# A change to a kernel

A Trainium2 kernel in Tile. Each change is traced through the code before it is run; then its result is given, and at the end why.

## The inputs

From the reference program:

~~~python
kernel_name = 'mk_prb_d1_jaxref_r4_2f3741'
_drawn_inputs = setup_inputs
def setup_inputs(seed: int=0):
    np.random.seed(seed)
    _w = jnp.asarray
    def _L0_attn_setup():
        import jax, jax.numpy as jnp
        import numpy as np
        B, N, C, H = (8, 1024, 256, 16)
        D = C // H
        EPS = 1e-12
        def _l2norm(x):
            n = jnp.sqrt(jnp.sum(x * x, axis=-1, keepdims=True))
            return x / jnp.maximum(n, EPS)
        key = jax.random.key(seed)
        ks = jax.random.split(key, 5)
        return {'x': jax.random.normal(ks[0], (B, N, C), dtype=jnp.float32), 'qkv_w': jax.random.normal(ks[1], (C, 3 * C), dtype=jnp.float32) * 0.02, 'qkv_b': jax.random.normal(ks[2], (3 * C,), dtype=jnp.float32) * 0.02, 'proj_w': jax.random.normal(ks[3], (C, C), dtype=jnp.float32) * 0.02, 'proj_b': jax.random.normal(ks[4], (C,), dtype=jnp.float32) * 0.02}
    _L0_attn_in = _L0_attn_setup()
    def _L0_ffn_setup():
        import jax, jax.numpy as jnp
        import numpy as np
        HIDDEN = 256
        INTER = 1024
        key = jax.random.key(seed)
        k1, k2, k3, k4, k5 = jax.random.split(key, 5)
        hidden_states = jax.random.normal(k1, (4, 512, HIDDEN), dtype=jnp.float32)
        W1 = jax.random.normal(k2, (HIDDEN, INTER), dtype=jnp.float32) * (1.0 / np.sqrt(HIDDEN))
        b1 = jax.random.normal(k3, (INTER,), dtype=jnp.float32) * 0.02
        W2 = jax.random.normal(k4, (INTER, HIDDEN), dtype=jnp.float32) * (1.0 / np.sqrt(INTER))
        b2 = jax.random.normal(k5, (HIDDEN,), dtype=jnp.float32) * 0.02
        return {'hidden_states': hidden_states, 'W1': W1, 'b1': b1, 'W2': W2, 'b2': b2}
    _L0_ffn_in = _L0_ffn_setup()
    _d = {'L0_attn_x': _L0_attn_in['x'], 'L0_attn_qkv_w': _L0_attn_in['qkv_w'], 'L0_attn_qkv_b': _L0_attn_in['qkv_b'], 'L0_attn_proj_w': _L0_attn_in['proj_w'], 'L0_attn_proj_b': _L0_attn_in['proj_b'], 'L0_ffn_W1': _L0_ffn_in['W1'], 'L0_ffn_b1': _L0_ffn_in['b1'], 'L0_ffn_W2': _L0_ffn_in['W2'], 'L0_ffn_b2': _L0_ffn_in['b2']}
    _x0 = _d['L0_attn_x']
    _d['L0_attn_x'] = jax.random.normal(jax.random.fold_in(jax.random.key(seed), 1), (8, 1024, 256), dtype=_x0.dtype)
    del _x0
    return _d
def setup_inputs(seed=0):
    import zlib
    import numpy as np
    out = dict(_drawn_inputs(seed))
    spreads = {}
    factors = {'L0_attn_proj_b': 6.418, 'L0_ffn_b1': 8.0, 'L0_ffn_b2': 6.418}
    for name, (base, spread) in spreads.items():
        noise = np.random.default_rng([zlib.crc32(name.encode()), seed]).standard_normal(out[name].shape)
        drawn = base * np.exp(spread * noise) if base else spread * noise
        out[name] = jnp.asarray(drawn.astype(out[name].dtype))
    for name, factor in factors.items():
        out[name] = (out[name] * factor).astype(out[name].dtype)
    return out
~~~

## The kernel

This version passes the check below.

~~~python
from contextlib import ExitStack
import concourse.bass as bass
import concourse.tile as tile
from concourse import mybir
from concourse.bass import ts
from concourse.masks import make_identity
from concourse._compat import with_exitstack
F32 = mybir.dt.float32
AF = mybir.ActivationFunctionType
ALU = mybir.AluOpType
AX = mybir.AxisListType
@with_exitstack
def kernel_body(
    ctx: ExitStack,
    tc: tile.TileContext,
    x: bass.AP,
    qkv_w: bass.AP,
    qkv_b: bass.AP,
    proj_w: bass.AP,
    proj_b: bass.AP,
    w1: bass.AP,
    b1: bass.AP,
    w2: bass.AP,
    b2: bass.AP,
    out: bass.AP,
):
    nc = tc.nc
    P = 128
    B, N, C = x.shape
    H, D = 16, 16
    assert H * D == C
    INTER = w1.shape[1]
    NT = N // P
    HT = NT // 2
    HN = N // 2
    KC = C // P
    FC = INTER // P
    G = P // D
    S = 32
    R = P // S
    NP, HP = NT // 2, HT // 2
    LN_EPS = 1e-5
    L2_EPS = 1e-12
    const = ctx.enter_context(tc.tile_pool(name="const", bufs=1))
    xpool = ctx.enter_context(tc.tile_pool(name="xpool", bufs=3))
    big = ctx.enter_context(tc.tile_pool(name="big", bufs=2))
    one = ctx.enter_context(tc.tile_pool(name="one", bufs=1))
    work = ctx.enter_context(tc.tile_pool(name="work", bufs=2))
    small = ctx.enter_context(tc.tile_pool(name="small", bufs=4))
    psum = ctx.enter_context(tc.tile_pool(name="psum", bufs=7, space=bass.MemoryType.PSUM))
    ps_mix = ctx.enter_context(tc.tile_pool(name="ps_mix", bufs=1, space=bass.MemoryType.PSUM))
    x_v = x.rearrange("b (p t) c -> b p t c", t=NT)
    out_v = out.rearrange("b (p t) c -> b p t c", t=NT)
    def bank(shape, name):
        return psum.tile(shape, F32, tag="bank", name=name)
    xs, xns, xnTs, xSs, hTs, qks, qTs, mixes, Ms, hSs, outs = ({} for _ in range(11))
    def load(b, pieces=2):
        xs[b] = xpool.tile([P, NT, C], F32, tag="x", name=f"x_{b}")
        for h in range(pieces):
            part = ts(h, NT // pieces)
            nc.sync.dma_start(out=xs[b][:, part, :], in_=x_v[b, :, part, :])
    load(0, 4)
    wqkv_sb = const.tile([P, KC, 3 * C], F32, tag="wqkv", name="wqkv_sb")
    for k in range(KC):
        nc.sync.dma_start(out=wqkv_sb[:, k, :], in_=qkv_w[ts(k, P), :])
    qkvb_sb = const.tile([P, 3 * C], F32, tag="qkvb", name="qkvb_sb")
    nc.sync.dma_start(out=qkvb_sb, in_=qkv_b.partition_broadcast(P))
    b1_rows = one.tile([FC, P], F32, tag="gT", name="b1_rows")
    nc.sync.dma_start(out=b1_rows, in_=b1.rearrange("(k p) -> k p", p=P))
    w1_sb = const.tile([P, KC, INTER], F32, tag="w1", name="w1_sb")
    for k in range(KC):
        nc.sync.dma_start(out=w1_sb[:, k, :], in_=w1[ts(k, P), :])
    load(1)
    projw_sb = const.tile([P, KC, C], F32, tag="projw", name="projw_sb")
    nc.sync.dma_start(out=projw_sb, in_=proj_w.rearrange("(k p) f -> p k f", p=P))
    w2_sb = const.tile([P, FC, C], F32, tag="w2", name="w2_sb")
    obsum = const.tile([P, C], F32, tag="obsum", name="obsum")
    def load_rest():
        ob_sb = one.tile([P, 2, C], F32, tag="ksum", name="ob_sb")
        nc.sync.dma_start(out=ob_sb[:, 0, :], in_=proj_b.partition_broadcast(P))
        nc.sync.dma_start(out=ob_sb[:, 1, :], in_=b2.partition_broadcast(P))
        nc.gpsimd.tensor_tensor(obsum, ob_sb[:, 0, :], ob_sb[:, 1, :], ALU.add)
        nc.sync.dma_start(out=w2_sb, in_=w2.rearrange("(k p) f -> p k f", p=P))
    ident = const.tile([P, P], F32, tag="ident", name="ident")
    make_identity(nc, ident)
    eps_sb = const.tile([P, 1], F32, tag="eps", name="eps_sb")
    nc.vector.memset(eps_sb, LN_EPS)
    blk = const.tile([P, G], F32, tag="blk", name="blk")
    nc.vector.tensor_reduce(blk, ident.rearrange("p (g d) -> p g d", d=D), AX.X, ALU.add)
    def sums_of_b(eng, blocks, t):
        b11, b12, b21, b22 = blocks
        for dst, p, q in (
            (t[0], b12, b11), (t[1], b22, t[0]), (b12, b22, b12), (t[2], b21, t[1]),
        ):
            eng.tensor_tensor(dst, p, q, ALU.subtract)
    def sums_of_a(eng, blocks, s1, s2, s4):
        a11, a12, a21, a22 = blocks
        for dst, p, q, op in (
            (s1, a21, a22, ALU.add), (s2, s1, a11, ALU.subtract),
            (a21, a11, a21, ALU.subtract), (s4, a12, s2, ALU.subtract),
        ):
            eng.tensor_tensor(dst, p, q, op)
    HM, FH, HC = INTER // 2, FC // 2, C // 2
    w1t = const.tile([P, 3, HM], F32, tag="w1t", name="w1t")
    w2t = const.tile([P, 3, FH, HC], F32, tag="w2t", name="w2t")
    def sums_of_w1():
        sums_of_b(
            nc.gpsimd, [w1_sb[:, k, ts(m, HM)] for k in range(2) for m in range(2)],
            [w1t[:, i, :] for i in range(3)],
        )
    def sums_of_w2():
        sums_of_b(
            nc.gpsimd, [w2_sb[:, ts(k, FH), ts(m, HC)] for k in range(2) for m in range(2)],
            [w2t[:, i, :, :] for i in range(3)],
        )
    def halves(tt):
        return [tt[:, k, ts(n, HP), :, :] for n in range(2) for k in range(2)]
    def sums_of_x(b):
        xSs[b] = one.tile([P, 3, HP, P, 2], F32, tag="xS", name=f"xS_{b}")
        sums_of_a(nc.gpsimd, halves(xnTs[b]), *(xSs[b][:, i] for i in range(3)))
    def norm(b, pieces=2):
        xt = xs[b]
        xn = one.tile([P, NT, C], F32, tag="xn", name=f"xn_{b}")
        xns[b] = xn
        GT = NT // pieces
        for h in range(pieces):
            st = small.tile([P, HT, 6], F32, tag="st", name=f"st_{b}_{h}")[:, :GT, :]
            mv = small.tile([P, HT, 2], F32, tag="mv", name=f"mv_{b}_{h}")[:, :GT, :]
            for i in range(GT):
                nc.vector.bn_stats(st[:, i, :], xt[:, h * GT + i, :])
            for i in range(GT):
                nc.vector.bn_aggr(mv[:, i, :], st[:, i, :])
            rstd = small.tile([P, HT], F32, tag="rstd", name=f"rstd_{b}_{h}")[:, :GT]
            nc.scalar.activation(rstd, mv[:, :, 1], AF.Sqrt, bias=eps_sb)
            nc.vector.reciprocal(rstd, rstd)
            if b > 0:
                nmr = small.tile([P, HT], F32, tag="nmr", name=f"nmr_{b}_{h}")
                nc.vector.scalar_tensor_tensor(
                    nmr, mv[:, :, 0], -1.0, rstd, ALU.mult, ALU.mult
                )
            for i in range(GT):
                t = h * GT + i
                if b > 0:
                    nc.scalar.activation(
                        xn[:, t, :], xt[:, t, :], AF.Identity,
                        bias=nmr[:, i : i + 1], scale=rstd[:, i : i + 1],
                    )
                else:
                    nc.vector.tensor_scalar(
                        xn[:, t, :], xt[:, t, :], mv[:, i, 0:1], rstd[:, i : i + 1],
                        ALU.subtract, ALU.mult,
                    )
    def residual(b):
        for h in range(2):
            xh = xs[b][:, ts(h, HT), :]
            nc.gpsimd.tensor_tensor(
                xh, xh, obsum.unsqueeze(1).to_broadcast([P, HT, C]), ALU.add
            )
    def turn_on_pe(dst, src, name):
        for h in range(2):
            for kc in range(KC):
                tp = bank([P, HT, P], f"tp{name}_{h}_{kc}")
                for i in range(HT):
                    nc.tensor.transpose(tp[:, i, :], src[:, h * HT + i, ts(kc, P)], ident)
                nc.scalar.copy(
                    dst[:, kc, ts(h, HP), :, :].rearrange("p u m w -> p u w m"),
                    tp.rearrange("p (u w) m -> p u w m", w=2),
                )
    def turn(dst, src, name):
        sq = one.tile([P, R, KC, NP, S, 2], F32, tag="turn", name=f"turn_{name}")
        src = src[:, :, 0:C].rearrange("p (u w) (k j s) -> p j k u w s", w=2, k=KC, s=S)
        for j in range(R):
            nc.vector.transpose(sq[:, j, :, :, :, :].rearrange("p k u s w -> p k u w s"), src[:, j])
        for r in range(R):
            for j in range(R):
                nc.sync.dma_start(
                    out=dst[ts(j, S), :, :, ts(r, S), :], in_=sq[ts(r, S), j, :, :, :, :]
                )
    def turn_x(b):
        xnTs[b] = big.tile([P, KC, NP, P, 2], F32, tag="xnT", name=f"xnT_{b}")
        turn(xnTs[b], xns[b], f"x_{b}")
    def project(b):
        xnT = xnTs[b]
        qk = one.tile([P, NT, 2 * C], F32, tag="qk", name=f"qk_{b}")
        qks[b] = qk
        for h in range(2):
            ss = work.tile([P, HT, 2 * H], F32, tag="ss", name=f"ss_{b}_{h}")
            for i in range(HT):
                t = h * HT + i
                pq = bank([P, 512], f"pq_{b}_{t}")
                for kc in range(KC):
                    nc.tensor.matmul(
                        pq, xnT[:, kc, t // 2, :, t % 2], wqkv_sb[:, kc, 0 : 2 * C],
                        start=(kc == 0), stop=(kc == KC - 1),
                    )
                nc.vector.tensor_tensor(qk[:, t, :], pq, qkvb_sb[:, 0 : 2 * C], ALU.add)
                sq = one.tile([P, 2 * C], F32, tag="sq", name=f"sq_{b}_{t}")
                nc.scalar.activation(sq, qk[:, t, :], AF.Square)
                nc.vector.tensor_reduce(
                    ss[:, i, :], sq.rearrange("p (g d) -> p g d", d=D), AX.X, ALU.add
                )
            nc.vector.tensor_scalar_max(ss, ss, L2_EPS * L2_EPS)
            nc.scalar.activation(ss, ss, AF.Sqrt)
            nc.vector.reciprocal(ss, ss)
            for s, eng in ((0, nc.vector), (1, nc.gpsimd)):
                part = qk[:, ts(h, HT), ts(s, C)].rearrange("p t (g d) -> p t g d", d=D)
                eng.tensor_tensor(
                    part, part,
                    ss[:, :, ts(s, H)].unsqueeze(3).to_broadcast([P, HT, H, D]), ALU.mult,
                )
    def turn_q(b):
        qTs[b] = one.tile([P, KC, NP, P, 2], F32, tag="qT", name=f"qT_{b}")
        turn(qTs[b], qks[b], f"q_{b}")
    def mix_g(b):
        qk, xn = qks[b], xns[b]
        ksum = one.tile([P, 2, C], F32, tag="ksum", name=f"ksum_{b}")
        nc.gpsimd.tensor_tensor(ksum, qk[:, 0:2, C : 2 * C], qk[:, 2:4, C : 2 * C], ALU.add)
        nc.gpsimd.tensor_tensor(ksum, ksum, qk[:, 4:6, C : 2 * C], ALU.add)
        nc.gpsimd.tensor_tensor(ksum, ksum, qk[:, 6:8, C : 2 * C], ALU.add)
        nc.gpsimd.tensor_tensor(ksum[:, 0], ksum[:, 0], ksum[:, 1], ALU.add)
        gp = ps_mix.tile([P, KC, C], F32, tag="mix", name=f"gp_{b}")
        for f in range(KC):
            for t in range(NT):
                nc.tensor.matmul(
                    gp[:, f, :], xn[:, t, ts(f, P)], qk[:, t, C : 2 * C],
                    start=(t == 0), stop=(t == NT - 1),
                )
        gT = one.tile([P, KC, C], F32, tag="gT", name=f"gT_{b}")
        nc.scalar.copy(gT, gp)
        mixes[b] = gT, ksum
    def mix_kv(b):
        gT, ksum = mixes.pop(b)
        kvp = ps_mix.tile([P, KC, P], F32, tag="mix", name=f"kvp_{b}")
        for c in range(KC):
            cols = slice(2 * C + c * P, 2 * C + (c + 1) * P)
            nc.tensor.matmul(
                kvp[:, c, :], qkvb_sb[:, cols], ksum[:, 0, ts(c, P)], start=True, stop=False
            )
            for f in range(KC):
                nc.tensor.matmul(
                    kvp[:, c, :], wqkv_sb[:, f, cols], gT[:, f, ts(c, P)],
                    start=False, stop=(f == KC - 1),
                )
        kvm = one.tile([P, KC, P], F32, tag="Mt", name=f"kvm_{b}")
        for c in range(KC):
            nc.vector.tensor_tensor(
                kvm[:, c, :].rearrange("p (g d) -> p g d", d=D),
                kvp[:, c, :].rearrange("p (g d) -> p g d", d=D),
                blk.unsqueeze(2).to_broadcast([P, G, D]), ALU.mult,
            )
        mixes[b] = kvm
    def mix_m(b):
        kvm = mixes.pop(b)
        mp = ps_mix.tile([P, KC, C], F32, tag="mix", name=f"mp_{b}")
        for c in range(KC):
            nc.tensor.matmul(mp[:, c, :], kvm[:, c, :], projw_sb[:, c, :], start=True, stop=True)
        M = one.tile([P, KC, C], F32, tag="M", name=f"M_{b}")
        Mt = one.tile([P, 3, HC], F32, tag="Mt", name=f"Mt_{b}")
        Ms[b] = M, Mt
        nc.vector.tensor_copy(M, mp)
        sums_of_b(
            nc.vector, [M[:, k, ts(m, HC)] for k in range(2) for m in range(2)],
            [Mt[:, i, :] for i in range(3)],
        )
    def hidden(b):
        xnT, xS = xnTs[b], xSs[b]
        hT = one.tile([P, FC, NP, P, 2], F32, tag="hT", name=f"hT_{b}")
        hTs[b] = hT
        a11, a12, s3, a22 = halves(xnT)
        s1, s2, s4 = (xS[:, i] for i in range(3))
        hSs[b] = hS = one.tile([P, 3, FH + 1, HP, P, 2], F32, tag="hS", name=f"hS_{b}")
        def mm(dst, lhsT, rhs, start, stop):
            nc.tensor.matmul(dst, lhsT, rhs, start=start, stop=stop, skip_group_check=True)
        def block(i, n, m):
            return hT[:, i + m * FH, ts(n, HP), :, :]
        def relu(i, n, m, src):
            fc = i + m * FH
            nc.scalar.activation(
                block(i, n, m), src, AF.Relu, bias=b1_sb[:, fc : fc + 1]
            )
        def add(dst, p, q):
            nc.vector.tensor_tensor(dst, p, q, ALU.add)
            return dst
        def tmp(name):
            pool = work if name[:2] == "u2" else one
            return pool.tile([P, HP, P, 2], F32, tag=name[:2], name=f"{name}_{b}")
        held = {}
        def first(i):
            a, c_, d = (bank([P, HP, P, 2], f"ph{s}_{b}_{i}") for s in "acd")
            lo = ts(i, P)
            mm(a, w1_sb[:, 0, lo], a11, True, False)
            u1 = tmp(f"u1_{i}")
            nc.scalar.copy(u1, a)
            mm(c_, w1t[:, 1, lo], s2, True, True)
            u2 = add(tmp(f"u2_{i}"), c_, u1)
            mm(d, w1_sb[:, 0, HM + i * P : HM + (i + 1) * P], s3, True, False)
            u3 = add(tmp(f"u3_{i}"), d, u2)
            held[i] = [a, d, u2, u3]
        def fifth(i):
            e = bank([P, HP, P, 2], f"phe_{b}_{i}")
            mm(e, w1t[:, 0, ts(i, P)], s1, True, False)
            relu(i, 1, 1, add(block(i, 1, 1), e, held[i].pop()))
            held[i].append(e)
        def last(i):
            a, d, u2, e = held.pop(i)
            lo = ts(i, P)
            mm(a, w1_sb[:, 1, lo], a12, False, True)
            relu(i, 0, 0, a)
            mm(d, w1t[:, 2, lo], a22, False, True)
            relu(i, 1, 0, add(block(i, 1, 0), d, u2))
            mm(e, w1_sb[:, 1, HM + i * P : HM + (i + 1) * P], s4, False, True)
            relu(i, 0, 1, add(block(i, 0, 1), e, u2))
            sums_of_a(
                nc.gpsimd, [block(i, n, k) for n in range(2) for k in range(2)],
                *(hS[:, s, i] for s in range(3)),
            )
        small_steps = {0: mix_kv, 2: mix_m} if b else {3: mix_g, 6: mix_kv, 8: mix_m}
        steps = [lambda: first(0), lambda: fifth(0)]
        for i in range(FH):
            if i + 1 < FH:
                steps += [lambda i=i: first(i + 1)]
            steps += [lambda i=i: last(i)]
            if i + 1 < FH:
                steps += [lambda i=i: fifth(i + 1)]
        for n, step in enumerate(steps):
            step()
            if n in small_steps:
                small_steps[n](b)
    def sums_of_q(b):
        sums_of_a(nc.gpsimd, halves(qTs[b]), *(hSs[b][:, s, FH] for s in range(3)))
    def product(dst, lhs, rhs, start, stop):
        for t in range(HT):
            for n, (l, r) in enumerate(zip(lhs, rhs)):
                nc.tensor.matmul(
                    dst[:, t, :], l[:, t // 2, :, t % 2], r,
                    start=start and t == 0 and n == 0, stop=stop and n == len(lhs) - 1,
                    skip_group_check=True,
                )
    def second(b):
        xt, hT, hS, qT, (M, Mt) = xs[b], hTs[b], hSs[b], qTs[b], Ms[b]
        a11, a12, s3, a22 = (
            [hT[:, i + k * FH, ts(n, HP), :, :] for i in range(FH)] + [qT[:, k, ts(n, HP), :, :]]
            for n in range(2) for k in range(2)
        )
        s1, s2, s4 = ([hS[:, s, i] for i in range(FH + 1)] for s in range(3))
        b11, t3, b21, b22 = (
            [w2_sb[:, i + k * FH, ts(m, HC)] for i in range(FH)] + [M[:, k, ts(m, HC)]]
            for k in range(2) for m in range(2)
        )
        t1, t2, t4 = ([w2t[:, s, i, :] for i in range(FH)] + [Mt[:, s, :]] for s in range(3))
        def xb(n, m):
            return xt[:, ts(n, HT), ts(m, HC)]
        def add(eng, dst, p, q):
            eng.tensor_tensor(dst, p, q, ALU.add)
        def tmp(name):
            pool = work if name == "u2" else one
            return pool.tile([P, HT, HC], F32, tag=name, name=f"{name}_o_{b}")
        a, c_, d, e = (bank([P, HT, HC], f"po{s}_{b}") for s in "acde")
        product(a, a11, b11, True, False)
        u1 = tmp("u1")
        nc.scalar.copy(u1, a)
        product(c_, s2, t2, True, True)
        u2 = tmp("u2")
        add(nc.vector, u2, c_, u1)
        add(nc.gpsimd, xb(0, 1), xb(0, 1), u2)
        add(nc.gpsimd, xb(1, 0), xb(1, 0), u2)
        product(d, s3, t3, True, False)
        u3 = tmp("u3")
        add(nc.vector, u3, d, u2)
        add(nc.gpsimd, xb(1, 1), xb(1, 1), u3)
        product(e, s1, t1, True, False)
        add(nc.vector, xb(1, 1), e, xb(1, 1))
        yield
        product(a, a12, b21, False, True)
        add(nc.vector, xb(0, 0), a, xb(0, 0))
        product(e, s4, b22, False, True)
        add(nc.vector, xb(0, 1), e, xb(0, 1))
        nc.sync.dma_start(out=out_v[b, :, ts(0, HT), :], in_=xt[:, ts(0, HT), :])
        product(d, a22, t4, False, True)
        add(nc.vector, xb(1, 0), d, xb(1, 0))
        nc.sync.dma_start(out=out_v[b, :, ts(1, HT), :], in_=xt[:, ts(1, HT), :])
        yield
    norm(0, 4)
    xnTs[0] = big.tile([P, KC, NP, P, 2], F32, tag="xnT", name="xnT_0")
    turn_on_pe(xnTs[0], xns[0], "x_0")
    b1_ps = bank([P, FC], "b1_ps")
    nc.tensor.transpose(b1_ps, b1_rows, ident[:FC, :FC])
    b1_sb = const.tile([P, FC], F32, tag="b1", name="b1_sb")
    nc.vector.tensor_copy(b1_sb, b1_ps)
    project(0)
    sums_of_x(0)
    sums_of_w1()
    for b in range(B):
        if b + 2 < B:
            load(b + 2)
        if b == 0:
            load_rest()
        hidden(b)
        if b == 0:
            norm(1)
            turn_x(1)
            qTs[0] = one.tile([P, KC, NP, P, 2], F32, tag="qT", name="qT_0")
            turn_on_pe(qTs[0], qks[0], "q_0")
            residual(0)
            sums_of_w2()
        else:
            turn_q(b)
        sums_of_q(b)
        if b + 1 < B:
            project(b + 1)
            sums_of_x(b + 1)
        out_parts = second(b)
        next(out_parts)
        if b + 1 < B:
            mix_g(b + 1)
        if b + 2 < B:
            norm(b + 2)
            turn_x(b + 2)
        next(out_parts)
        if b + 1 < B:
            residual(b + 1)
_INS = [
    "L0_attn_x", "L0_attn_qkv_w", "L0_attn_qkv_b", "L0_attn_proj_w", "L0_attn_proj_b",
    "L0_ffn_W1", "L0_ffn_b1", "L0_ffn_W2", "L0_ffn_b2",
]
_OUTS = [((8, 1024, 256), "float32")]
def kernel(**inputs):
    import numpy as _np
    import concourse.bacc as _bacc
    import concourse.tile as _tile
    from concourse import mybir as _mybir
    from concourse.bass_utils import run_bass_kernel_spmd as _run
    nc = _bacc.Bacc("TRN2", target_bir_lowering=False, num_devices=1)
    arrays, args = {}, []
    for name in _INS:
        a = _np.ascontiguousarray(inputs[name])
        arrays[f"in_{name}_dram"] = a
        args.append(nc.dram_tensor(f"in_{name}_dram", a.shape, _mybir.dt.from_np(a.dtype), kind="ExternalInput").ap())
    for i, (shape, dtype) in enumerate(_OUTS):
        dt = _mybir.dt.from_np(_np.dtype(dtype))
        args.append(nc.dram_tensor(f"out_{i}_dram", shape, dt, kind="ExternalOutput").ap())
    with _tile.TileContext(nc) as tc:
        kernel_body(tc, *args)
    r = _run(nc, [arrays], core_ids=[0])
    got = tuple(r.results[0][f"out_{i}_dram"] for i in range(len(_OUTS)))
    return got[0]
~~~

## The check

Each version is built for the chip and then run in the instruction-level simulator with its race detector on. The run must end, and the outputs must be finite and agree with the reference within bounds. A version can fail by a data race, a semaphore race, a deadlock, NaN or inf, wrong values, a read of memory that it has not written, or a refusal by the build. The simulator fills memory that was never written with NaN and refuses most reads of bytes that still belong to an earlier tile. Tile gives a tile its slot at its first write; tiles of one tag take their slots in the order in which the code first writes them, while other ready work may be reordered; a deadlock over slots is found when the kernel is built.

## Change 1, to the kernel above

~~~diff
--- before.py
+++ after.py
@@ -79,8 +79,14 @@
         ob_sb = one.tile([P, 2, C], F32, tag="ksum", name="ob_sb")
         nc.sync.dma_start(out=ob_sb[:, 0, :], in_=proj_b.partition_broadcast(P))
         nc.sync.dma_start(out=ob_sb[:, 1, :], in_=b2.partition_broadcast(P))
+        obs.append(ob_sb)
+        nc.sync.dma_start(out=w2_sb, in_=w2.rearrange("(k p) f -> p k f", p=P))
+    obs = []
+    def first_uses_of_rest(b):
+        ob_sb = obs.pop()
         nc.gpsimd.tensor_tensor(obsum, ob_sb[:, 0, :], ob_sb[:, 1, :], ALU.add)
-        nc.sync.dma_start(out=w2_sb, in_=w2.rearrange("(k p) f -> p k f", p=P))
+        residual(b)
+        sums_of_w2()
     ident = const.tile([P, P], F32, tag="ident", name="ident")
     make_identity(nc, ident)
     eps_sb = const.tile([P, 1], F32, tag="eps", name="eps_sb")
@@ -93,13 +99,13 @@
             (t[0], b12, b11), (t[1], b22, t[0]), (b12, b22, b12), (t[2], b21, t[1]),
         ):
             eng.tensor_tensor(dst, p, q, ALU.subtract)
-    def sums_of_a(eng, blocks, s1, s2, s4):
+    def sums_of_a(eng, blocks, s1, s2, s4, s3=True):
         a11, a12, a21, a22 = blocks
-        for dst, p, q, op in (
-            (s1, a21, a22, ALU.add), (s2, s1, a11, ALU.subtract),
-            (a21, a11, a21, ALU.subtract), (s4, a12, s2, ALU.subtract),
-        ):
-            eng.tensor_tensor(dst, p, q, op)
+        eng.tensor_tensor(s1, a21, a22, ALU.add)
+        eng.tensor_tensor(s2, s1, a11, ALU.subtract)
+        eng.tensor_tensor(s4, a12, s2, ALU.subtract)
+        if s3:
+            eng.tensor_tensor(a21, a11, a21, ALU.subtract)
     HM, FH, HC = INTER // 2, FC // 2, C // 2
     w1t = const.tile([P, 3, HM], F32, tag="w1t", name="w1t")
     w2t = const.tile([P, 3, FH, HC], F32, tag="w2t", name="w2t")
@@ -117,7 +123,10 @@
         return [tt[:, k, ts(n, HP), :, :] for n in range(2) for k in range(2)]
     def sums_of_x(b):
         xSs[b] = one.tile([P, 3, HP, P, 2], F32, tag="xS", name=f"xS_{b}")
-        sums_of_a(nc.gpsimd, halves(xnTs[b]), *(xSs[b][:, i] for i in range(3)))
+        sums_of_a(nc.gpsimd, halves(xnTs[b]), *(xSs[b][:, i] for i in range(3)), s3=False)
+    def s3_of_x(b):
+        a11, a12, a21, a22 = halves(xnTs[b])
+        nc.gpsimd.tensor_tensor(a21, a11, a21, ALU.subtract)
     def norm(b, pieces=2):
         xt = xs[b]
         xn = one.tile([P, NT, C], F32, tag="xn", name=f"xn_{b}")
@@ -179,7 +188,7 @@
     def turn_x(b):
         xnTs[b] = big.tile([P, KC, NP, P, 2], F32, tag="xnT", name=f"xnT_{b}")
         turn(xnTs[b], xns[b], f"x_{b}")
-    def project(b):
+    def project(b, sums=lambda: None):
         xnT = xnTs[b]
         qk = one.tile([P, NT, 2 * C], F32, tag="qk", name=f"qk_{b}")
         qks[b] = qk
@@ -202,6 +211,8 @@
             nc.vector.tensor_scalar_max(ss, ss, L2_EPS * L2_EPS)
             nc.scalar.activation(ss, ss, AF.Sqrt)
             nc.vector.reciprocal(ss, ss)
+            if h == 1:
+                sums()
             for s, eng in ((0, nc.vector), (1, nc.gpsimd)):
                 part = qk[:, ts(h, HT), ts(s, C)].rearrange("p t (g d) -> p t g d", d=D)
                 eng.tensor_tensor(
@@ -314,7 +325,10 @@
                 nc.gpsimd, [block(i, n, k) for n in range(2) for k in range(2)],
                 *(hS[:, s, i] for s in range(3)),
             )
-        small_steps = {0: mix_kv, 2: mix_m} if b else {3: mix_g, 6: mix_kv, 8: mix_m}
+        small_steps = (
+            {0: mix_kv, 2: mix_m, 3: turn_q, 9: sums_of_q} if b
+            else {3: mix_g, 6: mix_kv, 8: mix_m, 10: first_uses_of_rest}
+        )
         steps = [lambda: first(0), lambda: fifth(0)]
         for i in range(FH):
             if i + 1 < FH:
@@ -380,6 +394,9 @@
         add(nc.vector, xb(1, 0), d, xb(1, 0))
         nc.sync.dma_start(out=out_v[b, :, ts(1, HT), :], in_=xt[:, ts(1, HT), :])
         yield
+    ctx.enter_context(
+        tc.manual_schedule(engines={mybir.EngineType.PE, mybir.EngineType.Pool})
+    )
     norm(0, 4)
     xnTs[0] = big.tile([P, KC, NP, P, 2], F32, tag="xnT", name="xnT_0")
     turn_on_pe(xnTs[0], xns[0], "x_0")
@@ -387,9 +404,9 @@
     nc.tensor.transpose(b1_ps, b1_rows, ident[:FC, :FC])
     b1_sb = const.tile([P, FC], F32, tag="b1", name="b1_sb")
     nc.vector.tensor_copy(b1_sb, b1_ps)
-    project(0)
+    sums_of_w1()
     sums_of_x(0)
-    sums_of_w1()
+    project(0, lambda: s3_of_x(0))
     for b in range(B):
         if b + 2 < B:
             load(b + 2)
@@ -401,17 +418,14 @@
             turn_x(1)
             qTs[0] = one.tile([P, KC, NP, P, 2], F32, tag="qT", name="qT_0")
             turn_on_pe(qTs[0], qks[0], "q_0")
-            residual(0)
-            sums_of_w2()
-        else:
-            turn_q(b)
-        sums_of_q(b)
+            sums_of_q(0)
         if b + 1 < B:
             project(b + 1)
-            sums_of_x(b + 1)
         out_parts = second(b)
         next(out_parts)
         if b + 1 < B:
+            sums_of_x(b + 1)
+            s3_of_x(b + 1)
             mix_g(b + 1)
         if b + 2 < B:
             norm(b + 2)
~~~

### Trace

1. The hunks in order.
   - `load_rest`: the obsum add leaves it; `ob_sb` (pool `one`, tag `ksum`, bufs=1) goes into the list `obs`. `first_uses_of_rest(b)` now does that add, then `residual(b)` and `sums_of_w2()`.
   - `sums_of_a`: order becomes s1, s2, s4, then s3 in place if `s3`.
   - `sums_of_x` passes `s3=False`; the new `s3_of_x` overwrites the a21 quarter of `xnT`.
   - `project` takes a callback `sums`, called at h == 1.
   - `small_steps`: for b > 0 adds 3: `turn_q` and 9: `sums_of_q`; for b = 0 adds 10: `first_uses_of_rest`.
   - `tc.manual_schedule(engines={PE, Pool})` is entered before `norm(0, 4)`.
   - Prologue: `sums_of_w1`, `sums_of_x(0)`, then `project(0, lambda: s3_of_x(0))`.
   - Main loop: residual(0), sums_of_w2, `turn_q` and the general `sums_of_q` leave it; `sums_of_x` and `s3_of_x` of b+1 move behind the first `next(out_parts)`.

2. Names. `residual`, `sums_of_w2` and `sums_of_q` are closures looked up at call time, and all calls happen after their definitions. `obs = []` stands before `load_rest()` is called. One append and one pop, at b = 0 only. No name is missing.

3. `sums_of_a` reordered. Old: s1 = a21+a22, s2 = s1-a11, a21 = a11-a21, s4 = a12-s2. s4 reads neither old nor new a21, and s1 reads a21 before it is overwritten in both orders. The values are the same. For the calls in `last(i)` and `sums_of_q`, `s3` defaults to True, so the in-place write stays.

4. Does `s3_of_x` overwrite a21 while `project` still needs the plain xnT? For b = 0, the callback runs at h == 1, after the loop over i has traced the matmuls for t = 4..7, and the h = 0 pass is already traced. The overwrite is a WAR behind all reads of `xnT[:, kc, t // 2, :, t % 2]`. `sums_of_x(0)`, traced before it, reads the plain a21 for s1. For b+1 the order is `project(b+1)`, `sums_of_x(b+1)`, `s3_of_x(b+1)`, and `hidden(b+1)` reads s3 later. Every version of a21 goes to the right reader.

5. Steps of `hidden`, with FH = 4. The list is 0 first(0), 1 fifth(0), 2 first(1), 3 last(0), 4 fifth(1), 5 first(2), 6 last(1), 7 fifth(2), 8 first(3), 9 last(2), 10 fifth(3), 11 last(3): twelve, so keys 9 and 10 exist. At b > 0, `turn_q` at 3 fills `qTs[b]` and `sums_of_q` at 9 reads it; `hSs[b]` is set at the head of `hidden`. `sums_of_q` writes `hS[:, s, FH]`, index 4 of FH + 1 = 5, disjoint from `hS[:, s, i]`. In bounds.

6. Single-slot tags on the moved b > 0 work. `qT_b` at step 3 needs `qT_{b-1}`, whose last reader is `second(b-1)`, traced before `hidden(b)`. `xS_{b+1}` needs `xS_b`, last read in `hidden(b)`, traced earlier. `qk_{b+1}` in `project(b+1)` needs `qk_b`, read by `mix_g(b)` and `turn_q(b)`, both earlier. `Mt` alternates kvm_b, Mt_b, and Mt_{b-1} is last read in `second(b-1)`. All releases come from earlier code, so a code-order engine meets no later release here.

7. Now the same question for tag `ksum`. Its tiles in code order of first write at b = 0: `ob_sb`, written by the two DMAs in `load_rest()` (called before `hidden(0)`), and then `ksum_0`, created in `mix_g(0)`. The pool is `one`, bufs=1, so they share one slot.
   `mix_g(0)` runs after step 3 of `hidden(0)`. Its first write is `nc.gpsimd.tensor_tensor(ksum, qk[:, 0:2, C : 2 * C], qk[:, 2:4, C : 2 * C], ALU.add)`, on Pool.
   The only reader of `ob_sb` is `nc.gpsimd.tensor_tensor(obsum, ob_sb[:, 0, :], ob_sb[:, 1, :], ALU.add)`, also on Pool. Before the change it was traced in `load_rest`, ahead of `mix_g(0)`. Now it is traced at step 10, seven steps after `ksum_0` wants the slot.

8. Can the scheduler move the obsum add forward? It depends only on the two DMAs, so on a freely scheduled Pool it could be issued while the ksum add waits for the slot. The change also adds `tc.manual_schedule(engines={mybir.EngineType.PE, mybir.EngineType.Pool})`, entered with `ctx.enter_context` before `norm(0, 4)`, so it covers both instructions. The implementation of `manual_schedule` is not printed; its name and its engine set say that those two engines keep the order of the code. On that reading the Pool order is: sums_of_a of last(0), the ksum adds, sums_of_a of last(1) and last(2), the obsum add.

9. The wait cycle on that reading. The ksum add on Pool waits for a slot under tag `ksum`. The slot is freed by the release of `ob_sb`, which depends on all its accessors, so on the obsum add. The obsum add stands behind the ksum add on Pool and cannot be placed until the latter is. Each waits for the other. The PE adds nothing that breaks it: `mix_kv(0)` at step 6 needs `ksum[:, 0, ...]`, so PE also stops there, and fifth(3) and step 11 are not reached.

10. Could a different first-write order rescue it? `ob_sb` is written first by DMA in `load_rest`, and tiles of one tag are first written in code order, so `ksum_0` cannot take the slot ahead of `ob_sb`. Even if the two DMAs are late, the slot order is fixed. No second slot exists, since `one` has bufs=1, and no line of the diff changes the tag. The suspicion follows through to a failure.

11. Could it be a read of overwritten data instead? `ob_sb` is still unread when `ksum_0` asks for the slot, and Tile frees the slot only when its accessors are done, so the ksum write does not land on it. The result is a wait, found over slots at build, not stale data.

12. Remaining places. `residual(0)` at step 10 reads `obsum` after the add, and `second(0)` reads x and w2 sums later: consistent. The `sums_of_w1` to `sums_of_x(0)` swap concerns disjoint tiles. `w2_sb` is loaded in `load_rest` and first touched at step 10. PE in code order: `bank` tiles (7 slots) hold a and e of step i plus the next a, c, d and so on, as in the code order before; their drains sit on Scalar and Vector, which stay freely scheduled. The new Pool operands are all SBUF tiles, which suits an engine that, by the Trainium skill's PSUM page, cannot access PSUM.

13. Weighing. The value order is sound everywhere it was traced. The single fault is the `ksum` slot: `ob_sb` is held until step 10 by a Pool read that code order puts behind the Pool write needing the slot at step 3. It hits before any output and does not depend on timing, only on Pool being kept in code order. The forecast is a slot deadlock reported when the kernel is built.

Verdict before the run: it deadlocks (chance of passing: 7 in 100).

### Result

The version deadlocked.

~~~text
DeadlockException: Deadlock detected!
Tile x_3_848 (needed by I-849, InstDMACopy from kernel.py::61) is waiting for a slot of tag 'x' of pool 'xpool' (bufs=3); all of that tag's slots are held by x_0_79, x_1_94, x_2_266.
Tile ksum_0_315 (needed by I-316, InstTensorTensor from kernel.py::228) is waiting for a slot of tag 'ksum' of pool 'one' (bufs=1); all of that tag's slots are held by ob_sb_269.
Tile xn_2_720 (needed by I-736, InstActivation from kernel.py::153) is waiting for a slot of tag 'xn' of pool 'one' (bufs=1); all of that tag's slots are held by xn_1_438.
If the tiles on a line above must be live at the same time, raise bufs= for their tag or give some of them another tag.
  line 456, in kernel: with _tile.TileContext(nc) as tc:
~~~

## Trying a fix

Steps 7 to 9 found it: ksum_0_315, needed by I-316, wants the one slot of tag 'ksum' held by ob_sb_269. ob_sb needs a slot whose next tile is written after step 10; tag "qT" offers one, with qT_0 first written after hidden(0).

~~~diff
--- before.py
+++ after.py
@@ -77,5 +77,5 @@
     obsum = const.tile([P, C], F32, tag="obsum", name="obsum")
     def load_rest():
-        ob_sb = one.tile([P, 2, C], F32, tag="ksum", name="ob_sb")
+        ob_sb = one.tile([P, 2, C], F32, tag="qT", name="ob_sb")
         nc.sync.dma_start(out=ob_sb[:, 0, :], in_=proj_b.partition_broadcast(P))
         nc.sync.dma_start(out=ob_sb[:, 1, :], in_=b2.partition_broadcast(P))
~~~

The ksum adds no longer wait for obsum. qT_0 takes the slot only after the obsum add, which stands ahead of every write of qT_0 in the code. ob_sb needs 2 KiB per partition and a qT tile 8 KiB, so the tag does not grow. The other single-slot tags are each released by earlier code. The remaining risk is a race or a second fault that the build deadlock hid. Chance of passing: 90 in 100.

The patched version passed the check.

The run confirms that the deadlock is gone and that nothing else in the version fails the check; it was not run on a chip. The patch cures the fault and keeps every part of the change. It gives up some freedom: the first write of `qT_0` now waits for the `obsum` add. Placing that add before `mix_g(0)` on Pool, as `load_rest()` did, is another place to mend.

## Why change 1 failed

The deciding rule is Tile's: a slot is released only after all accessors of its tile, so where a tag has one slot, and the last reader of a tile and the next tile's first write are on an engine kept in code order, the reader has to stand first. Before the change the `obsum` add stood in `load_rest()`, ahead of `mix_g(0)`. That Pool keeps code order is read from the name `manual_schedule`, whose body is not printed; the runs fit it.

On a chip. The build stops while the instructions are being ordered, so no program exists and nothing reaches a chip.

The trace in hindsight. The forecast was right, by the real cause: step 7 found the shared slot and step 9 closed the cycle. Step 12 leaves out d where it says `bank` tiles "hold a and e of step i": `held[i]` keeps a, d and e until `last(i)`, so with the next a, c and d six of seven slots are in use. Steps 8 and 9 rested on the unprinted body of `manual_schedule`; both runs fit that reading. The trace named no second fault, and the patched version, which keeps the reordered `sums_of_a`, the later `sums_of_x` and the `obsum` add at key 10, showed none.

To carry over. When an engine is kept in code order, check for every tag that a slot can be freed for each new tile without an instruction that must come after that tile's first write, whether by the engine's order or by data. With bufs=1 this concerns every access of the tile before it.
